# A change to a kernel

A Trainium2 kernel in Tile. Each change is traced through the code before it is run; then its result is given, and at the end why.

## The kernel

This version passes the check below. Parts that the changes do not touch are left out, as marked.

~~~python
from contextlib import ExitStack
from collections import deque
from heapq import heapify, heapreplace
from math import exp
from random import Random
import numpy as np
import concourse.bass as bass
import concourse.tile as tile
from concourse import mybir
F32 = mybir.dt.float32
F32R = mybir.dt.float32r
BF16 = mybir.dt.bfloat16
AF = mybir.ActivationFunctionType
ALU = mybir.AluOpType
AX = mybir.AxisListType
PSUM = bass.MemoryType.PSUM
DRAM = bass.MemoryType.DRAM
P = 128
D = 256
H = 16
C = 16
E = 8
HID = 128
QC = 512
TQ = QC // P
VW = 4 * (C + 1) + 15
EPS = 1e-5
SCALE = 1.0 / 16.0
BIG = 3e38
LEAD0 = 3
LEAD = 6
HORIZON = 46
COMMIT = 10
LATE = 0.01, 0.1, 16
TURNS = 60
NET = 6
BANKS = 7
class Plan:
    class Engine:
        def __init__(self, real, book):
            self.real, self.book = real, book
        def __getattr__(self, name):
            f = getattr(self.real, name)
            def call(*a, **k):
                r = f(*a, **k)
                aps = [x for x in list(a) + list(k.values()) if hasattr(x, "tensor")]
                self.book(name, aps[0], aps[1:], k)
                return r
            return call
    def __init__(self):
        self.clock = dict.fromkeys(("PE", "DVE", "ACT", "POOL", "SP"), 0.0)
        self.ready, self.read, self.before = {}, {}, {}
        self.rings = {}
        self.mode, self.drained, self.group, self.fresh = None, 0.0, [0.0, 0.0], [True, True]
    def wrap(self, key, real):
        return Plan.Engine(real, getattr(self, "book_" + key.lower()))
    def level(self):
        t = max(self.clock.values())
        self.clock = dict.fromkeys(self.clock, t)
        self.group = [t, t]
        for d in self.ready, self.read:
            for k in d:
                d[k] = min(d[k], t)
    def when(self, *tiles):
        return max([self.ready.get(x.tensor.name, 0.0) for x in tiles], default=0.0)
    def opened(self, ring, n, t):
        r = self.rings.setdefault(ring, [])
        if len(r) >= n:
            self.before[t.tensor.name] = r[-n]
        r.append(t.tensor.name)
        return t
    def free(self, ring, n):
        r = self.rings.get(ring, [])
        return self.read.get(r[-n], float("inf")) if len(r) >= n else 0.0
    def waits(self, out, ins, lat):
        w = max([self.ready.get(x.tensor.name, 0.0) + lat for x in ins], default=0.0)
        before = self.before.pop(out.tensor.name, None)
        return w if before is None else max(w, self.read.get(before, 0.0) + 55)
    def run(self, key, out, ins, ns, w, end):
        name = out.tensor.name
        t = max(self.clock[key], w)
        self.clock[key] = t + ns
        for x in ins:
            self.read[x.tensor.name] = max(self.read.get(x.tensor.name, 0.0), t + ns + end)
        self.ready[name] = max(self.ready.get(name, 0.0), t + ns + end)
        return t
# ... lines 87 to 119 left out
    def book_dve(self, name, out, ins, k):
        self.run("DVE", out, ins, 66 + 1.04 * max(x.free_size() for x in [out] + ins), self.waits(out, ins, 40), 85)
    def book_act(self, name, out, ins, k):
        self.run("ACT", out, ins, 20 + 0.875 * out.free_size() + 130 * (len(ins) - 1), self.waits(out, ins, 105), 105)
    def book_pool(self, name, out, ins, k):
        self.run("POOL", out, ins, 180 + 2.1 * out.free_size() + (800 if k or out.free_size() < 8 else 0), self.waits(out, ins, 60), 60)
    def book_sp(self, name, out, ins, k):
        self.run("SP", out, ins, 60, self.waits(out, ins, 100), 2300 + out.size() / 40)
class Ahead:
    def __init__(self):
        self.random = Random(1).random
    def run(self, seq, i, state):
        (pe, g0, g1, drained, f0, f1, mode, dve, act, ban, exps, free, nm, ns, na, no, vfree, ip, idd, late) = state
# ... lines 133 to 268 left out
        def again():
            nonlocal state
            k = 0
            while k < len(later):
                if self.run(later[k:k + 1], 0, state) is not None:
                    state = self.end
                    out.append(later.pop(k))
                    k = 0
                else:
                    k += 1
# ... lines 279 to 292 left out
        def mark(i):
            del marks[i + 1:]
            for k in range(i * step, n - step, step):
                self.run(seq[k:k + step], 0, marks[-1])
                marks.append(self.end)
# ... lines 298 to 300 left out
        for _ in range(turns):
# ... lines 302 to 325 left out
    cols, at, parts = {}, 0, []
    def put(name, a):
        nonlocal at
        a = np.broadcast_to(np.asarray(a, np.float32), (P, np.shape(a)[-1]))
        cols[name] = (at, at + a.shape[1])
        parts.append(a)
        at += a.shape[1]
# ... lines 333 to 347 left out
def pad_array(L):
    pad = np.zeros((32, L), np.float32)
    pad[15] = 1.0
    return pad
def body(tc, B, L, cols, x, wqkv, bqk, wst, bst, bv, wo, bo, wg, w1, w2, w3, sw1, sw2, sw3, ebias, cst, pad, out):
    nc = tc.nc
    plan = Plan()
    V, S, G, T = (plan.wrap(*x) for x in (("DVE", nc.vector), ("ACT", nc.scalar), ("POOL", nc.gpsimd), ("PE", nc.tensor)))
    Q = plan.wrap("SP", nc.sync)
    nchunk = B * L // QC
    NT = B * L // P
    NK = L // P
    NKC = L // QC
    NPER = L // QC
    MXS = 2 * 4 * 2 * NKC // NK
    ctx = ExitStack()
    pool = lambda name, bufs=1, space=None: ctx.enter_context(
        tc.tile_pool(name=name, bufs=bufs, **({"space": space} if space else {})))
    cp = pool("const")
    sb = pool("sb")
    ps_av = pool("ps_av", 1, PSUM)
    first_m = tc.tile_pool(name="first_m", bufs=3, space=PSUM)
    ps_m, ps_b = first_m.__enter__(), None
    dr = pool("dr", 1, DRAM)
    r2 = lambda a: a.rearrange("p a b -> p (a b)")
    def need(kind, ns=0, *tiles, more=0, act=940):
        return kind, ns, tiles, more, act
    def gate(open_):
        return "g", open_, (), 0, 0
    def mtile(name):
        if ps_b is None:
            return plan.opened("m", 3, ps_m.tile([P, 512], F32, tag="m", name=name))
        k = min(range(BANKS), key=lambda k: (plan.free(f"b{k}", 1), k))
        return plan.opened(f"b{k}", 1, ps_b.tile([P, 512], F32, tag=f"b{k}", name=name))
    stile = mtile
    def rows(t, c):
        return t[c * QC:(c + 1) * QC, :].rearrange("(t p) d -> p t d", p=P)
    f4s, f4_dead = [], {""}
    def f4(name, dt=F32):
        f4s.append(name)
        return sb.tile([P, 2, QC], dt, tag="f4", name=name, bufs=3)
    def f4_free(n):
        return all(x in f4_dead for x in ([""] * 3 + f4s)[-3:][:n])
    def hl(name, tag="hp", bufs=2):
        return [sb.tile([P, 2, QC], F32R, tag=tag, name=f"{name}{q}", bufs=bufs) for q in "hl"]
    xin = {}
    def load_x(ch, **kw):
        xin[ch] = sb.tile([P, TQ, D], F32, name=f"x_{ch}", **(kw or dict(tag="x", bufs=2)))
        Q.dma_start(xin[ch], rows(x, ch))
    load_x(0)
    cs = cp.tile([P, cst.shape[1]], F32, tag="cs", name="cs")
    K = {n: cs[:, a:b] for n, (a, b) in cols.items()}
    ident = K["ident"]
    def load_w(src, tag, bufs):
        tmp = sb.tile([P, 2, src.shape[1]], F32, tag=tag, name="wt", bufs=bufs)
        Q.dma_start(tmp, src.rearrange("(t p) n -> p t n", p=P))
        return tmp
    def split(name, tmp, out=None, eng=None):
        h, l = out or [cp.tile([P, 2, tmp.shape[2]], F32R, tag=f"{name}{q}", name=f"{name}{q}") for q in "hl"]
        S.copy(h, tmp)
        (eng or V).tensor_tensor(l, tmp, h.bitcast(F32), ALU.subtract)
        return h, l
    def small(name, src, shape):
        t = cp.tile(shape, F32, tag=name, name=name)
        Q.dma_start(t, src)
        return t
# ... lines 414 to 423 left out
    wob = sb.tile([P, 2, QC], F32, tag="et", name="wob", bufs=6)
# ... lines 425 to 427 left out
    def mm3(o, lhs, rhs, lsl, rsl):
        k = 0
        for t in range(2):
            for a, b in ((0, 0), (0, 1), (1, 0)):
                T.matmul(o, lhs[a][:, t, lsl], rhs[b][:, t, rsl], start=k == 0, stop=k == 5)
                k += 1
    def mm3g(o, lhs, rhs, lsl, rsl):
        k = 0
        for t in range(2):
            for a, b in ((0, 0), (0, 1), (1, 0)):
                T.matmul(o, lhs[a][:, t, lsl], rhs[b][:, t, rsl], start=k == 0, stop=k == 5)
                k += 1
            if t == 0:
                yield need("c2", 705)
    kst = [cp.tile([P, 2, L], F32R, tag=f"kst{i}", name=f"kst{i}") for i in range(2)]
    qst = [cp.tile([P, 2, QC], F32R, tag=f"qst{i}", name=f"qst{i}") for i in range(3)]
    kd = [dr.tile([H, 64, L], F32, tag=f"kd{i}", name=f"kd{i}") for i in range(B)]
    qd = [dr.tile([H, 64, L], F32, tag=f"qd{i}", name=f"qd{i}") for i in range(B)]
    vd = [dr.tile([P, 4, NK, VW], F32, tag=f"vd{i}", name=f"vd{i}") for i in range(B)]
    ad = [dr.tile([H, 32, L], F32, tag=f"ad{i}", name=f"ad{i}") for i in range(B)]
    resd = dr.tile([B * L, D], F32, tag="resd", name="resd")
    nhalf = cp.tile([P, TQ], F32, tag="nhalf", name="nhalf")
    V.memset(nhalf, -0.5)
    def fill_rows(t, r0, h0, h1, tok=slice(0, L)):
        src = pad[r0:r0 + 16, tok]
        Q.dma_start(t[h0:h1, 48:64, tok], src.unsqueeze(0).broadcast_to([h1 - h0, 16, src.shape[1]]))
    def layernorm(X, Y, name):
        st = sb.tile([P, TQ, 6], F32, tag="bnst", name=f"st_{name}", bufs=2)
        mv = sb.tile([P, TQ, 2], F32, tag="bnmv", name=f"mv_{name}", bufs=2)
        rs = sb.tile([P, 2, TQ], F32, tag="bnrs", name=f"rs_{name}", bufs=2)
# ... lines 458 to 470 left out
    def to_channels(src, name, keep=None, fast=False, out=None):
        h, l = out or hl(f"t_{name}")
        if not fast:
            for c in range(2):
                f = keep[:, c, :] if keep is not None else sb.tile([P, QC], F32, tag="qkf", name=f"f_{name}{c}", bufs=2)
                pt = stile(f"pt_{name}{c}")
                for i in range(TQ):
                    T.transpose(pt[:, i * P:(i + 1) * P], src[:, i, c * P:(c + 1) * P], ident)
                S.copy(f, pt)
                G.tensor_copy(h[:, c, :], f)
                G.tensor_tensor(l[:, c, :], f, h[:, c, :].bitcast(F32), ALU.subtract)
                if c == 0:
                    yield need("s1", 436, act=470)
            return h, l
        for c in range(2):
            pt = mtile(f"pt_{name}{c}")
            for i in range(TQ):
                T.transpose(pt[:, i * P:(i + 1) * P], src[:, i, c * P:(c + 1) * P], ident)
            S.copy(keep[:, c, :], pt)
            S.copy(h[:, c, :], pt)
            V.tensor_tensor(l[:, c, :], pt, h[:, c, :].bitcast(F32), ALU.subtract)
            yield
        return h, l
    mark = {}
    xTs = {}
    vts = [cp.tile([P, 4, 2, VW], F32, tag=f"vt{i}", name=f"vt{i}") for i in range(2)]
    for t in vts:
        G.memset(t, 1.0)
    def qk_proj(b, c, m, alloc=None):
# ... lines 500 to 511 left out
        hi = sb.tile([P, QC], F32R, tag="hi", name=f"hi_{n}", bufs=3)
        lo = sb.tile([P, QC], F32R, tag="lo", name=f"lo_{n}", bufs=3)
        f = sb.tile([P, QC], F32, tag="qkf", name=f"qkf_{n}", bufs=2)
        S.activation(f, pp, AF.Identity, bias=b_qk[:, m:m + 1])
        (S.copy if alloc else G.tensor_copy)(hi, f)
        mark["G"] = G.tensor_tensor(lo, f, hi.bitcast(F32), ALU.subtract).ins
# ... lines 518 to 521 left out
    def v_proj(b, c, half, alloc=None):
# ... lines 523 to 526 left out
        for j in range(2):
            i = 2 * half + j
            mm3(pv[:, j * D:(j + 1) * D], xT, w_v, slice(i * P, (i + 1) * P), slice(0, D))
            if not alloc and j == 0:
                yield need("c2", 705)
        if alloc:
            yield
        for j in range(2):
            S.copy(vt[:, :, j, 0:68].rearrange("p g (h c) -> p g h c", c=17)[:, :, :, 0:16],
                   pv[:, j * D:(j + 1) * D].rearrange("p (g h c) -> p g h c", g=4, c=16))
        k0 = c * TQ + 2 * half
        Q.dma_start(vd[b][:, :, k0:k0 + 2, :], vt)
    xls = {}
    def norm(b, c):
        n = f"{b}_{c}"
        xls[b, c] = sb.tile([P, TQ, D], F32, tag="xn" if b == 0 and c % 2 else "xl", name=f"xl_{n}", bufs=1)
        yield from layernorm(xin[b * NPER + c], xls[b, c], f"a{n}")
    def residual(b, c):
        ch = b * NPER + c
        X, xl = xin.pop(ch), xls[b, c]
        for i in range(TQ):
            G.tensor_tensor(X[:, i, :], X[:, i, :], xl[:, i, :], ALU.add)
            if i % 2:
                yield need("p", 1400)
        for i in range(TQ):
            G.tensor_tensor(X[:, i, :], X[:, i, :], b_o, ALU.add)
            if i % 2:
                yield need("p", 1400 if i == 1 else 0)
        Q.dma_start(rows(resd, ch), X)
    normed, turned_x, stored = set(), set((0, c) for c in range(NPER)), set((0, c) for c in range(NPER))
    def prev(b, c, n=1):
        k = b * NPER + c - n
        return k // NPER, k % NPER
    def qkv_first(b, c):
        yield gate(lambda: prev(b, c, 2) in stored)
        load_x(b * NPER + c)
        tok = slice(c * QC, (c + 1) * QC)
        fill_rows(kd[b], 0, 0, H, tok)
        fill_rows(qd[b], 16, 0, H, tok)
        yield gate(lambda: prev(b, c) in stored and prev(b, c) in turned_x)
        yield need("d", 420, xin[b * NPER + c], more=3)
        yield from norm(b, c)
        normed.add((b, c))
        sums.append(store(b, c))
    def store(b, c):
        yield need("p", 1400, xls[b, c])
        yield from residual(b, c)
        stored.add((b, c))
    def qkv(b, c):
        yield gate(lambda: (b, c) in normed)
        yield need("s1", 436, xls[b, c], more=1, act=470)
        xTs[b, c] = yield from to_channels(xls[b, c], f"x{b}_{c}", out=hl(f"t_x{b}_{c}", "hq"))
        turned_x.add((b, c))
        for k, m in enumerate((2, 3, 0, 1)):
            yield need("s2", 705, *xTs[b, c], more=5 - k, act=470 if k < 4 else 660)
            yield from qk_proj(b, c, m)
        for half in range(2):
            yield need("s2", 705, *xTs[b, c], more=1 - half, act=530)
            yield from v_proj(b, c, half)
        del xTs[b, c]
    oh = cp.tile([P, NT, 2, E], BF16, tag="oh", name="oh")
    wgt = cp.tile([P, NT, 2], F32, tag="wgt", name="wgt")
    RN = {b * NPER + c: f"{b}_{c}" for b in range(B) for c in range(NPER)}
    def route(ch, x2T):
        n = f"{ch}"
        r = lambda nm, shape, dt=F32: sb.tile(shape, dt, tag="r_" + nm, name=f"{nm}_{n}", bufs=1)
        yield need("m1", 300, x2T)
# ... lines 594 to 652 left out
    ah = cp.tile([P, 2, HID], F32R, tag="ah", name="ah")
    al = cp.tile([P, 2, HID], F32R, tag="al", name="al")
    abT = cp.tile([P, E, 8], F32, tag="abT", name="abT")
    acc8 = cp.tile([8, D], F32, tag="acc8", name="acc8")
    x8 = cp.tile([P, 2, 8], F32, tag="x8", name="x8")
    def tables():
        with tc.issue_after(mark["G"]):
            G.memset(ah.bitcast(F32), 0.0)
            G.memset(al.bitcast(F32), 0.0)
        aT = sb.tile([P, 2, E, 8], F32, tag="aT8", name="aT8", bufs=1)
        bT = sb.tile([P, E, 8], F32, tag="bT8", name="bT8", bufs=1)
        wes = {}
        def load(e):
            wes[e] = sb.tile([P, 2, 2, HID], F32, tag="x", name=f"we_{e}", bufs=2)
            for q in range(2):
                Q.dma_start(wes[e][:, q], (w1, w3)[q][e].rearrange("(t p) n -> p t n", p=P))
        load(0)
        for e in range(E):
            if e + 1 < E:
                load(e + 1)
            yield need("s1", 450, wes[e])
            pa = stile(f"ta{e}")
            for q in range(2):
                for t in range(2):
                    T.matmul(pa[:, 8 * q:8 * q + 8], wes[e][:, q, t, :], x8[:, t, :], start=t == 0, stop=t == 1)
            S.copy(aT[:, 0, e, :], pa[:, 0:8])
            S.copy(bT[:, e, :], pa[:, 8:16])
        yield need("p", 300, aT, bT)
        G.tensor_copy(aT[:, 1], aT[:, 0])
        G.tensor_tensor(abT, bT, aT[:, 0], ALU.mult)
        yield need("s1", 109, aT)
        pt = stile("tb")
        T.transpose(pt[:, 0:P], aT.rearrange("p d e j -> p (d e j)"), ident)
        for d in range(2):
            r0 = 64 * d
            S.copy(ah[r0:r0 + 64, d, :], pt[r0:r0 + 64, 0:P])
            V.tensor_tensor(al[r0:r0 + 64, d, :], pt[r0:r0 + 64, 0:P], ah[r0:r0 + 64, d, :].bitcast(F32), ALU.subtract)
        yield need("p")
    NR = 2 * NT
    NR0 = NR - 2 * TQ
    of = oh.rearrange("p t s e -> p (t s) e")
    wf = wgt.rearrange("p t s -> p (t s)")
    M = {}
    def moe_first():
        yield gate(lambda: not side)
        cs_ = sb.tile([P, 2, E], F32, tag="m_cs", name="m_cs", bufs=1)
        wsq = sb.tile([P, NR], F32, tag="m_wsq", name="m_wsq", bufs=1)
        oj = sb.tile([P, NR, E], F32, tag="xl", name="m_oj", bufs=1)
        M.update(cs=cs_, wsq=wsq, oj=oj)
        yield need("d", 2000)
        moe_rows(0, NR0, 0)
        yield need("p")
    def moe_rows(r0, r1, k):
        cs_, wsq, oj = M["cs"], M["wsq"], M["oj"]
        V.tensor_reduce(cs_[:, k, :], of[:, r0:r1, :].rearrange("p r e -> p e r"), AX.X, ALU.add)
        G.tensor_tensor(wsq[:, r0:r1], wf[:, r0:r1], wf[:, r0:r1], ALU.mult)
        G.tensor_tensor(oj[:, r0:r1, :], of[:, r0:r1, :], wsq[:, r0:r1].unsqueeze(2).broadcast_to([P, r1 - r0, E]), ALU.mult)
    def moe():
        moe_rows(NR0, NR, 1)
        cs_, oj = M["cs"], M["oj"]
        pc = mtile("m_pc")
        for k in range(2):
            T.matmul(pc[0:E, 0:P], cs_[:, k, :], K["ones"], start=k == 0, stop=k == 1)
        tot = sb.tile([E, P], F32, tag="mr", name="m_tot", bufs=2)
        V.tensor_copy(tot, pc[0:E, 0:P])
        cum = mtile("m_cum")
        T.matmul(cum[:, 0:E + 1], tot, K["below"][0:E, :], start=True, stop=True)
        ge = sb.tile([P, NR, E + 1], BF16, tag="vst", name="m_ge", bufs=2)
        oe = sb.tile([P, NR, E], BF16, tag="hq", name="m_oe", bufs=2)
        gb = sb.tile([P, E, 32], F32, tag="qkf", name="m_gb", bufs=2)
        G.memset(gb, 0.0)
        w_2 = []
        pg = ps_av.tile([P, QC], F32, tag="av", name="pg")
        GR = 8
        NG = NR // GR
        ows, oTs, ths = {}, {}, {}
        def ranges(r0, r1):
            n = r1 - r0
            V.tensor_tensor(ge[:, r0:r1], K["rows"][:, r0:r1].unsqueeze(2).broadcast_to([P, n, E + 1]),
                            cum[:, 0:E + 1].unsqueeze(1).broadcast_to([P, n, E + 1]), ALU.is_ge)
            V.tensor_tensor(oe[:, r0:r1], ge[:, r0:r1, 0:E], ge[:, r0:r1, 1:E + 1], ALU.subtract)
        def pick(g):
            sl = slice(g * GR, (g + 1) * GR)
            ob = sb.tile([P, GR, E, 8], BF16, tag="x", name=f"ob_{g}", bufs=2)
            ow = ows[g] = sb.tile([P, GR, E, 8], F32, tag="lo", name=f"ow_{g}", bufs=3)
            ee = oe[:, sl, :].unsqueeze(3).broadcast_to([P, GR, E, 8])
            V.tensor_tensor(ob, ee, of[:, sl, :].unsqueeze(2).broadcast_to([P, GR, E, 8]), ALU.mult)
            G.tensor_tensor(ow, ee, oj[:, sl, :].unsqueeze(2).broadcast_to([P, GR, E, 8]), ALU.mult)
            pt = mtile(f"mo_{g}")
            obf = ob.rearrange("p r e j -> p (r e j)")
            for q in range(GR // 2):
                T.matmul(pt[:, q * P:(q + 1) * P], obf[:, q * P:(q + 1) * P], identb, start=True, stop=True)
            oT = oTs[g] = sb.tile([P, GR // 2, P], F32R, tag="hi", name=f"oT_{g}", bufs=3)
            V.tensor_copy(r2(oT), pt)
        def hidden(g):
# ... lines 748 to 752 left out
            th = ths[g] = sb.tile([P, GR, HID], F32, tag="et", name=f"mth_{g}", bufs=6)
            r0 = g * GR
            for q in range(4):
                S.activation(th[:, q, :], pu[0][:, q * HID:(q + 1) * HID], AF.Sigmoid, scale=wf[:, r0 + q:r0 + q + 1])
            V.tensor_tensor(th[:, 4:8, :], pu[1].rearrange("p (q h) -> p q h", q=4),
                            wf[:, r0 + 4:r0 + 8].unsqueeze(2).broadcast_to([P, 4, HID]), ALU.mult)
            S.activation(r2(th[:, 4:8, :]), r2(th[:, 4:8, :]), AF.Sigmoid)
        def gather(g):
            th, ow = ths.pop(g), ows.pop(g)
            for q in range(GR):
                k = 64 * (q % 2)
                T.matmul(pg[k:k + 64, 0:HID], ow[:, q].rearrange("p e j -> p (e j)"), th[:, q, :],
                         start=g == 0 and q < 2, stop=g == NG - 1 and q >= GR - 2, tile_position=(0, k))
        STEP = 4
        for g in range(NG + 2):
            if g % STEP == 0 and g < NG:
                ranges(g * GR, min(NR, (g + STEP) * GR))
            if g < NG:
                pick(g)
            if 1 <= g <= NG:
                hidden(g - 1)
            if g >= 2:
                gather(g - 2)
            if g == NG // 2:
                for h in range(2):
                    w_2.append(f4(f"w2_{h}").rearrange("p t (e n) -> p (t e) n", n=D))
                    Q.dma_start(w_2[h], w2[4 * h:4 * h + 4].rearrange("e p n -> p e n"))
            yield
        sg = sb.tile([P, HID], F32, tag="mr", name="m_sg", bufs=2)
        V.tensor_copy(sg, pg[:, 0:HID])
        ph = mtile("m_ph")
        T.matmul(ph[:, 0:64], sg, K["pair"], start=True, stop=True)
        V.tensor_tensor(gb[:, :, 0:8], ph[:, 0:64].rearrange("p (e j) -> p e j", e=E), abT, ALU.mult)
        pr = mtile("m_pr")
        for e in range(E):
            k = 32 * (e % 4)
            T.matmul(pr[k:k + 32, 0:D], gb[:, e, :], w_2[e // 4][:, e % 4, :], start=e < 4, stop=e >= 4, tile_position=(0, k))
        s4 = sb.tile([P, D], F32, tag="qkf", name="m_s4", bufs=2)
# ... lines 791 to 797 left out
    def post_first(b, c, nh=H):
# ... lines 799 to 802 left out
        s1 = sb.tile([P, w], F32, tag="s1", name=f"s1_{n}", bufs=1)[0:nh * QC // w, :]
# ... lines 804 to 810 left out
        rd = dr.tile([H * QC], F32, tag="rd", name=f"rd_{n}", bufs=2)
# ... lines 812 to 820 left out
    def halves(b, c, ahl):
        yield gate(lambda: (b, c) in scaled)
        aT, parts = scaled.pop((b, c))
        yield need("p", 5200, aT)
        for t, np_ in parts:
            G.tensor_copy(ahl[0][0:np_, t, :], aT[0:np_, t, :])
            G.tensor_tensor(ahl[1][0:np_, t, :], aT[0:np_, t, :], ahl[0][0:np_, t, :].bitcast(F32), ALU.subtract)
        f4_dead.add(f"aT_{b}_{c}")
    def post_a(b, c, ahl=None, space=None):
        ch = b * NPER + c
        n = f"{b}_{c}"
        fast = ahl is not None
        R = sb.tile([P, TQ, D], F32, tag="r", name=f"res_{n}", bufs=1)
        Q.dma_start(R, rows(resd, ch))
        if not fast:
            ahl = hl(f"at_{n}")
            yield from halves(b, c, ahl)
            yield need("m2", 705, *ahl, R, more=1)
        x1 = sb.tile([P, TQ, D], F32, tag="x1", name=f"x1_{n}", bufs=2)
        for half in range(2):
            po = mtile(f"po_{n}_{half}")
            for j in range(2):
                i = 2 * half + j
                mm3(po[:, j * D:(j + 1) * D], ahl, W["w_o"], slice(i * P, (i + 1) * P), slice(0, D))
                if j == 0 and not fast:
                    yield need("c2", 705)
            V.tensor_tensor(r2(x1[:, 2 * half:2 * half + 2, :]), po, r2(R[:, 2 * half:2 * half + 2, :]), ALU.add)
            yield need("d", 420, x1) if half else need("m2", 705)
        x2 = sb.tile([P, TQ, D], F32, tag="xn", name=f"x2_{n}", bufs=1)
        yield from layernorm(x1, x2, f"b{n}")
        yield gate(lambda: f4_free(1))
        yield need("s1", 436, x2, more=1, act=470)
        x2T = f4(f"x2T_{n}")
        x2hl = yield from to_channels(x2, f"x2{n}", keep=x2T, fast=fast, out=space)
        return ch, n, x1, x2T, x2hl
    last = {}
    def post_last():
        last["ahl"] = hl("at_last")
        yield from halves(B - 1, NPER - 1, last["ahl"])
    def last_heads(ao):
        pt = mtile("lh0")
        for i in range(TQ):
            T.transpose(pt[:, i * P:(i + 1) * P], ao[:, i * P:(i + 1) * P], ident)
        p4 = pt.rearrange("p (t h w) -> p t h w", t=TQ, w=32)
        rc = sb.tile([P, TQ, 4], F32, tag="rc", name="rc", bufs=1)
        at = sb.tile([P, TQ, P], F32, tag="qkf", name="lh_at", bufs=2)
        G.memset(at, 0.0)
        V.reciprocal(rc, p4[:, :, :, 16])
        V.tensor_tensor(at[:, :, 64:].rearrange("p t (h c) -> p t h c", c=16), p4[:, :, :, 0:16],
                        rc.unsqueeze(3).broadcast_to([P, TQ, 4, 16]), ALU.mult)
        pt = mtile("lh1")
        for i in range(TQ):
            T.transpose(pt[:, i * P:(i + 1) * P], at[:, i, :], ident)
        h, l = last["ahl"]
        S.copy(h[64:, 1, :], pt[64:, :])
        V.tensor_tensor(l[64:, 1, :], pt[64:, :], h[64:, 1, :].bitcast(F32), ALU.subtract)
    def write(ch, x1):
        if ch == 0:
            S.copy(acc8, x1[0:8, 0, :])
            Q.dma_start(out[8:P, :], x1[8:P, 0, :])
            Q.dma_start(out[P:QC, :].rearrange("(t p) d -> p t d", p=P), x1[:, 1:, :])
        else:
            Q.dma_start(rows(out, ch), x1)
    def shared(ch, n, x1, x2T, x2hl):
        yield gate(lambda: f4_free(1))
        yield need("s2", 705, *x2hl, more=3)
        hT = f4(f"hT_{n}")
        ths = []
        for m in range(2):
            pa = stile(f"pa_{n}_{m}")
            yield from mm3g(pa, W["s_1"], x2hl, slice(m * P, (m + 1) * P), slice(0, QC))
            th = sb.tile([P, QC], F32, tag="sth", name=f"th_{n}_{m}", bufs=2)
            sg = sb.tile([P, QC], F32, tag="lo", name=f"sg_{n}_{m}", bufs=3)
            S.activation(th, pa, AF.Tanh, scale=0.5)
            S.copy(sg, pa)
            G.tensor_tensor(th, th, K["ones"][:, 0:1].broadcast_to([P, QC]), ALU.add)
            G.tensor_tensor(th, th, sg, ALU.mult)
            ths.append(th)
            yield need("s2", 705, more=2 - 2 * m)
            pb = stile(f"pb_{n}_{m}")
            yield from mm3g(pb, W["s_3"], x2hl, slice(m * P, (m + 1) * P), slice(0, QC))
            S.mul(hT[:, m, :], pb, 0.5)
            G.tensor_tensor(hT[:, m, :], hT[:, m, :], th, ALU.mult)
            if m == 0:
                yield need("s2", 705, more=1)
        yield need("p", 4600, hT)
        hhl = hl(f"hT_{n}")
        G.tensor_copy(r2(hhl[0]), r2(hT))
        G.tensor_tensor(r2(hhl[1]), r2(hT), r2(hhl[0]).bitcast(F32), ALU.subtract)
        f4_dead.add(f"hT_{n}")
        for half in range(2):
            yield need("m2", 705, *hhl, more=1 - half)
            pd = mtile(f"pd_{n}_{half}")
            for j in range(2):
                i = 2 * half + j
                mm3(pd[:, j * D:(j + 1) * D], hhl, W["s_2"], slice(i * P, (i + 1) * P), slice(0, D))
                if j == 0:
                    yield need("c2", 705)
            xv = r2(x1[:, 2 * half:2 * half + 2, :])
            V.tensor_tensor(xv, pd, xv, ALU.add)
        write(ch, x1)
    def post_b(ch, n, x1, x2T, x2hl, rt, eng=G, hhl=None):
        hT = f4(f"hT_{n}")
        hhl = hhl or hl(f"hT_{n}")
        for m in range(2):
            pa = mtile(f"pa_{n}_{m}")
            mm3(pa, W["s_1"], x2hl, slice(m * P, (m + 1) * P), slice(0, QC))
            th = sb.tile([P, QC], F32, tag="sth", name=f"th_{n}_{m}", bufs=2)
            S.activation(th, pa, AF.Tanh, scale=0.5)
            if eng is G:
                yield
            if eng is None:
                S.copy(hT[:, m, :], pa)
                G.tensor_tensor(th, th, K["ones"][:, 0:1].broadcast_to([P, QC]), ALU.add)
                G.tensor_tensor(th, th, hT[:, m, :], ALU.mult)
            else:
                V.scalar_tensor_tensor(th, th, 1.0, pa, ALU.add, ALU.mult)
            yield
            next(rt, None)
            yield
            pb = mtile(f"pb_{n}_{m}")
            mm3(pb, W["s_3"], x2hl, slice(m * P, (m + 1) * P), slice(0, QC))
            if eng is None:
                S.mul(hT[:, m, :], pb, 0.5)
                G.tensor_tensor(hT[:, m, :], hT[:, m, :], th, ALU.mult)
            else:
                V.scalar_tensor_tensor(hT[:, m, :], pb, 0.5, th, ALU.mult, ALU.mult)
            S.copy(hhl[0][:, m, :], hT[:, m, :])
            (eng or G).tensor_tensor(hhl[1][:, m, :], hT[:, m, :], hhl[0][:, m, :].bitcast(F32), ALU.subtract)
            yield
            next(rt, None)
            yield
        yield
        for half in range(2):
            pd = mtile(f"pd_{n}_{half}")
            for j in range(2):
                i = 2 * half + j
                mm3(pd[:, j * D:(j + 1) * D], hhl, W["s_2"], slice(i * P, (i + 1) * P), slice(0, D))
            xv = r2(x1[:, 2 * half:2 * half + 2, :])
            V.tensor_tensor(xv, pd, xv, ALU.add)
            yield
        write(ch, x1)
    def spare(i):
        t = kst[1 - kslot[kset[-1]]][:, i // 2, (i % 2) * 2 * QC:(i % 2 + 1) * 2 * QC]
        return t.rearrange("p (t n) -> p t n", t=2)
    def post(b, c):
        p = yield from post_a(b, c)
        ch, x2T = p[0], p[3]
        if ch == 0:
            G.tensor_copy(x8, x2T[:, :, 0:8])
            if B == 1:
                queue.append(tables())
        side.append(route(ch, x2T))
        yield from shared(*p)
    def finish():
        def front():
            p = last["q"] = yield from post_a(B - 1, NPER - 1, last["ahl"], (spare(0), spare(1)))
            yield from route(p[0], p[3])
            yield from moe()
        def behind():
            while "q" not in last:
                yield
            yield from post_b(*last["q"], iter(()), None)
        live = [front(), behind()]
        while live:
            for g in list(live):
                try:
                    next(g)
                except StopIteration:
                    live.remove(g)
    queue, posts, side, norms, sums, firsts = (deque() for _ in range(6))
    done = {}
    posted = []
    todo = [8, 0]
    first_need = need("p")
    wants = {}
    units = [(b, g, c) for b in range(B - 1) for g in range(4) for c in range(NPER)]
    units += [(B - 1, g, c) for g in (3, 2, 1, 0) for c in range(NPER - 1)] + [(B - 1, g, NPER - 1) for g in range(4)]
    fresh = [u == 0 or units[u][:2] != units[u - 1][:2] for u in range(len(units))]
    kset = np.cumsum(fresh) - 1
    kslot = [int(k % 2) for k in range(kset[-1] + 1)]
# ... lines 1002 to 1004 left out
    def kq(u, p):
        s = kslot[kset[u]]
        if s == 2:
            return lambda r0, r1, k0, k1: spare_k[k0 // QC][r0:r1, p, k0 % QC:k0 % QC + k1 - k0], qst[u % 3][:, p, :]
        return lambda r0, r1, k0, k1: kst[s][r0:r1, p, k0:k1], qst[u % 3][:, p, :]
    def load_unit(u):
        b, g, c = units[u]
        if fresh[u] and u != len(units) - 3:
            src = kd[b][4 * g:4 * g + 4].rearrange("(p h) r n -> (h r) p n", p=2)
            if kslot[kset[u]] == 2:
                spare_k.extend(hl("k_hq", "hq"))
                spare_k.extend(sb.tile([P, 2, QC], F32R, tag="x", name=f"k_x{i}", bufs=2) for i in range(2))
                for i in range(4):
# ... lines 1018 to 1022 left out
    def load_v(u):
        b, g, c = units[u]
        if fresh[u]:
            vst[kset[u]] = sb.tile([P, NK, VW], F32, tag="vst", name=f"vst_{kset[u]}", bufs=2)
            mark["D"] = Q.dma_start(vst[kset[u]], vd[b][:, g]).ins
    turned = set()
    mms = [cp.tile([P, 32], F32R, tag=f"mm{i}", name=f"mm{i}") for i in range(2)]
# ... lines 1030 to 1032 left out
    def mx_stream():
        for u in range(len(units)):
            ms = sb.tile([P, 4, TQ, NKC], F32, tag="ms", name=f"ms_{u}", bufs=2)
# ... lines 1036 to 1052 left out
    def finish_mx(u, ms):
        mm = mms[u % 2]
        V.tensor_reduce(mm[:, 0:4 * TQ], ms.rearrange("p h q k -> p (h q) k"), AX.X, ALU.max, negate=True)
        mt = sb.tile([P, 32], F32, tag="mt", name=f"mt_{u}", bufs=2)
        V.transpose(mt, mm.bitcast(F32))
        to = qst[u % 3].bitcast(F32).rearrange("(j r) p (a n) -> j r p a n", j=2, n=P)[:, 63]
        for b in range(4):
            Q.dma_start(to[:, :, :, 32 * b:32 * b + 32], mt[32 * b:32 * b + 4 * TQ])
        turned.add(u)
    def finish_unit(u, av):
# ... lines 1063 to 1065 left out
        def out_():
            ao = sb.tile([P, QC], F32, tag="ao", name=f"ao_{u}", bufs=1)
# ... lines 1068 to 1081 left out
    ps_p = tc.tile_pool(name="ps_p", bufs=4, space=PSUM)
    ps_p4 = ps_p.__enter__()
    def alloc(name):
        return ps_p4.tile([P, 512], F32, tag="p", name=name)
    def run(gen):
        for _ in gen:
            pass
    def stack(c, q, p, dst):
        n = f"{q}{c}{p}"
        ps = alloc(f"sk_{n}")
        mm3(ps, first[q], xTs[0, c], slice(p * P, (p + 1) * P), slice(0, QC))
        yield
        f = sb.tile([P, QC], F32, tag="qkf", name=f"sf_{n}", bufs=2)
        hi = sb.tile([P, QC], F32R, tag="hi", name=f"sh_{n}", bufs=3)
        S.activation(f, ps, AF.Identity, bias=b_st[:, 2 * q + p:2 * q + p + 1])
        S.copy(hi, f)
        yield
        V.scalar_tensor_tensor(dst, hi.bitcast(F32), b_st[:, 4 + q:5 + q], f, ALU.mult, ALU.add)
    def key_stack(c, p):
        return stack(c, 0, p, kst[0][:, p, c * QC:(c + 1) * QC])
    def parts_of(name, tmp):
        t = sb.tile([P, 2, 2, D], F32R, tag="et", name=name, bufs=6)
        return split(name, tmp, (t[:, 0], t[:, 1]))
    def turn_half(c, half):
# ... lines 1106 to 1115 left out
        else:
            f = sb.tile([P, QC], F32, tag="lo", name=f"f_x0_{c}{half}", bufs=3)
            S.copy(f, pt)
            G.tensor_tensor(l, f, h.bitcast(F32), ALU.subtract)
    def bias_o():
        pb0 = alloc("bo")
        for t in range(2):
            T.matmul(pb0[:, :D], wob[:, t, D:D + P], wob[:, t, 0:D], start=t == 0, stop=t == 1)
        yield
        V.tensor_tensor(b_o, pb0[:, :D], b_o, ALU.add)
    def spread_q():
        for p in range(2):
            for j in range(2):
                r = slice(64 * j, 64 * j + 64)
                S.copy(qz[p][r, j, :], qst[0][r, p, :].bitcast(F32))
                yield
    def steps(gen, n=1):
        for _ in range(n):
            next(gen, None)
    def weave(*jobs):
        for k in range(16):
            next(mxs)
            for gen, at in jobs:
                if k in at:
                    next(gen, None)
        for gen, at in jobs:
            run(gen)
# ... lines 1143 to 1158 left out
    W = {}
    ENG = mybir.EngineType
    ordered = tc.manual_schedule(engines={ENG.Activation})
    ordered.__enter__()
    with tc.manual_schedule(engines={ENG.PE, ENG.DVE, ENG.Pool}):
        for i in range(2):
            qz.append(sb.tile([P, 2, QC], F32R, tag="et", name=f"qz{i}", bufs=6))
# ... lines 1166 to 1168 left out
        th = [turn_half(0, h) for h in range(2)]
# ... lines 1170 to 1172 left out
        w_v = cp.tile([P, 2, D], F32R, tag="w_vh", name="w_vh"), cp.tile([P, 2, D], F32R, tag="w_vl", name="w_vl")
# ... lines 1174 to 1176 left out
        for _ in range(2):
# ... lines 1178 to 1217 left out
    ps_b = pool("ps_b", 1, PSUM)
    def rest():
        for c, m in [(c, m) for m in (1, 3) for c in range(4)]:
            yield need("s2", 705, *xTs[0, c], more=3 - c, act=470)
            yield from qk_proj(0, c, m)
        for c in range(4):
            del xTs[0, c]
    def fill(i, h0, h1):
        with tc.issue_after(mark["D"]):
            fill_rows(kd[i], 0, h0, h1)
            fill_rows(qd[i], 16, h0, h1)
        yield need("p")
    def setup():
        G.memset(w_g, 0.0)
        G.tensor_copy(identb, ident)
        Q.dma_start(w_g[:, :, 0:E], wg.rearrange("(t p) n -> p t n", p=P))
        Q.dma_start(e_b, ebias.partition_broadcast(P))
        for n, src in (("w_o", wo), ("s_1", sw1), ("s_3", sw3), ("s_2", sw2)):
            t = load_w(src, "sth", 2)
            yield need("a", 530, t)
            W[n] = split(n, t, eng=G)
        with tc.issue_after(mark["D"]):
            fill_rows(kd[0], 0, 0, 4)
    w_g = cp.tile([P, 2, 32], F32, tag="w_g", name="w_g")
    e_b = cp.tile([P, E], F32, tag="e_b", name="e_b")
    identb = cp.tile([P, P], BF16, tag="identb", name="identb")
    INF = float("inf")
    NS = len(units) * NK
    nm, ns, na = (NK + LEAD0) * MXS, 0, 0
    NM = NS * MXS
    loaded, valued = {0, 1}, {0}
    es, et_free = {}, {}
    av = None
    nqkv = {}
    def enter(u):
        b, g, c = units[u]
        if u == 1:
            posts.append(setup())
        if u == 4 * NPER * (B - 1) - 8:
            queue.append(tables())
            todo[0] += 9
    def loads():
        u, kt = ns // (4 * NK), ns // 4 % NK
        v = len(loaded)
        if v < len(units) and (v < u + 2 or v == u + 2 and kt >= 4):
            b, g, _ = units[v]
            w = max([k for k in range(v) if kset[k] != kset[v] and kslot[kset[k]] == kslot[kset[v]]], default=-1)
            if w < u and (nqkv[b] if b else others if g > 1 else None) not in queue:
                load_unit(v)
                loaded.add(v)
        if kt >= NK // 2 and u + 1 < len(units) and u + 1 not in valued:
            load_v(u + 1)
            valued.add(u + 1)
    def do_m():
        nonlocal nm
        nm += 1
        next(mxs)
    def do_s():
        nonlocal ns
        u, kt, p, j = ns // (4 * NK), ns // 4 % NK, ns // 2 % 2, ns % 2
        if ns % (4 * NK) == 0:
            enter(u)
        kt_, qt_ = kq(u, p)
        st = stile(f"st_{u}_{kt}_{p}{j}")
        T.matmul(st, kt_(64 * j, 64 * j + 64, kt * P, (kt + 1) * P), qt_[64 * j:64 * j + 64, :], start=True, stop=True)
        if j == 0:
            es[ns // 2] = plan.opened("e", NET, sb.tile([P, 2, QC], F32, tag="et", name=f"et_{u}_{kt}_{p}", bufs=NET))
        et = es[ns // 2]
# ... lines 1286 to 1288 left out
    def do_a():
        nonlocal na, av
        u, kt = na // NK, na % NK
        if kt == 0:
            av = plan.opened("v", 1, ps_av.tile([P, QC], F32, tag="av", name=f"av_{u}"))
# ... lines 1294 to 1303 left out
    def step(jobs):
        g = jobs[0]
        if wants.get(id(g), first_need)[0] in ("m1", "m2", "s1", "s2"):
            todo[jobs is not queue] -= 1
        try:
            wants[id(g)] = next(g) or first_need
        except StopIteration:
            wants.pop(id(g), None)
            jobs.popleft()
    def heads():
        for jobs in (side, sums, norms, firsts) + ((queue, posts) if due() > 0.5 * rate() else (posts, queue)):
            if jobs:
                yield wants.get(id(jobs[0]), first_need), (lambda jobs=jobs: step(jobs))
# ... lines 1317 to 1330 left out
    def heavy(kinds, late=0):
        t = plan.clock["PE"]
        for n, go in heads():
            if n[0][0] in kinds and plan.when(*n[2]) <= (max(t, plan.clock["DVE"]) if n[0] == "d" else t) + late:
                return n, go
    def lights():
        while True:
            go, _ = light()
            if not go:
                return
            go()
    def do_p():
        nonlocal owed
        x = heavy("ms", 400)
        if not x:
            return
        x[1]()
        owed -= 1
        if x[0][0][1] == "2":
            lights()
            heavy("c", INF)[1]()
# ... lines 1352 to 1400 left out
    def rate():
        done = made / NK
        r = (sum(todo) + 12 * max(0, nchunk - 1 - len(posted)) + len(units) - done) / max(0.5, len(units) - SPARE - done)
        return max(r / NK, due())
    def due():
        done = made / NK
        return max([(todo[0] - 32 * (B - 1 - b) + 16 * b - SOON - done) / max(1.0, 16 * b - SOON - done)
                    for b in range(1, B) if nqkv[b] in queue], default=0.0) / NK
# ... lines 1409 to 1411 left out
        m_max, _, _, blocks, pieces = search.limits
# ... lines 1413 to 1443 left out
    LAG, SOON, SPARE = 2, 2.5, 1.5
# ... lines 1445 to 1456 left out
        for _ in fill(0, h, 2 * h):
            pass
    plan.level()
    with tc.manual_schedule(engines={ENG.PE, ENG.DVE, ENG.Pool}):
# ... lines 1461 to 1489 left out
        step(next(r for r in rows_ if r and (wants.get(id(r[0]), first_need)[0] != "g" or wants[id(r[0])][1]())))
    ao = sb.tile([P, QC], F32, tag="ao", name="ao_last", bufs=1)
# ... lines 1492 to 1495 left out
def stack_bias(b):
    t = np.zeros((2, 2, 2, 4, 16), np.float32)
    for q, b0 in enumerate((256, 0)):
        t[q, :, :, 0:3] = b[b0:b0 + 64].reshape(2, 2, 1, 16)
    t[0, :, :, 3, 15] = 1.0
    r = np.arange(P) % 64 // 16
    return np.concatenate([t.reshape(4, P).T] + [-(r == k)[:, None].astype(np.float32) for k in (2, 1)], 1)
def stack_weights(w):
    t = np.zeros((2, 4, 4, 16, D), np.float32)
    for q, b0 in enumerate((256, 0)):
        t[q, :, 0:3] = w[b0:b0 + 64].reshape(4, 1, 16, D)
    return t.reshape(2, D, D).transpose(0, 2, 1)
# ... lines 1508 to 1531 left out
def kernel(**inputs):
# ... lines 1533 to 1535 left out
    B, L, _ = inputs["L0_attn_x"].shape
    a, cols = _layout(inputs, B, L)
    nc = bacc.Bacc("TRN2", target_bir_lowering=False, num_devices=1)
    args = {n: nc.dram_tensor(n, v.shape, mybir.dt.from_np(v.dtype), kind="ExternalInput").ap() for n, v in a.items()}
    out = nc.dram_tensor("out", (B * L, D), F32, kind="ExternalOutput").ap()
# ... lines 1541 to 1545 left out
~~~

## The check

Each version is built for the chip and then run in the instruction-level simulator with its race detector on. The run must end, and the outputs must be finite and agree with the reference within bounds. A version can fail by a data race, a semaphore race, a deadlock, NaN or inf, wrong values, a read of memory that it has not written, or a refusal by the build. The simulator fills memory that was never written with NaN and refuses most reads of bytes that still belong to an earlier tile. Tile gives a tile its slot at its first write; tiles of one tag take their slots in the order in which the code first writes them, while other ready work may be reordered; a deadlock over slots is found when the kernel is built.

## Change 1, to the kernel above

~~~diff
--- before.py
+++ after.py
@@ -33,6 +33,7 @@
 COMMIT = 10
 LATE = 0.01, 0.1, 16
 TURNS = 60
+WARM = 1.5
 NET = 6
 BANKS = 7
 class Plan:
@@ -558,7 +559,7 @@
         k = b * NPER + c - n
         return k // NPER, k % NPER
     def qkv_first(b, c):
-        yield gate(lambda: prev(b, c, 2) in stored)
+        yield gate(lambda: prev(b, c, 2) in stored and ns > 4 * NK * WARM)
         load_x(b * NPER + c)
         tok = slice(c * QC, (c + 1) * QC)
         fill_rows(kd[b], 0, 0, H, tok)
@@ -765,6 +766,7 @@
                          start=g == 0 and q < 2, stop=g == NG - 1 and q >= GR - 2, tile_position=(0, k))
         STEP = 4
         for g in range(NG + 2):
+            last["at"] = g
             if g % STEP == 0 and g < NG:
                 ranges(g * GR, min(NR, (g + STEP) * GR))
             if g < NG:
@@ -853,7 +855,7 @@
         x2T = f4(f"x2T_{n}")
         x2hl = yield from to_channels(x2, f"x2{n}", keep=x2T, fast=fast, out=space)
         return ch, n, x1, x2T, x2hl
-    last = {}
+    last = {"at": -1}
     def post_last():
         last["ahl"] = hl("at_last")
         yield from halves(B - 1, NPER - 1, last["ahl"])
@@ -919,38 +921,31 @@
             xv = r2(x1[:, 2 * half:2 * half + 2, :])
             V.tensor_tensor(xv, pd, xv, ALU.add)
         write(ch, x1)
-    def post_b(ch, n, x1, x2T, x2hl, rt, eng=G, hhl=None):
-        hT = f4(f"hT_{n}")
-        hhl = hhl or hl(f"hT_{n}")
+    def post_b(ch, n, x1, x2T, x2hl):
+        hT, hhl = f4(f"hT_{n}"), hl(f"hT_{n}")
+        g2 = sb.tile([P, 2, QC], F32, tag="et", name=f"g2_{n}", bufs=6)
+        ths = [sb.tile([P, QC], F32, tag="sth", name=f"th_{n}_{m}", bufs=2) for m in range(2)]
         for m in range(2):
             pa = mtile(f"pa_{n}_{m}")
             mm3(pa, W["s_1"], x2hl, slice(m * P, (m + 1) * P), slice(0, QC))
-            th = sb.tile([P, QC], F32, tag="sth", name=f"th_{n}_{m}", bufs=2)
-            S.activation(th, pa, AF.Tanh, scale=0.5)
-            if eng is G:
-                yield
-            if eng is None:
-                S.copy(hT[:, m, :], pa)
-                G.tensor_tensor(th, th, K["ones"][:, 0:1].broadcast_to([P, QC]), ALU.add)
-                G.tensor_tensor(th, th, hT[:, m, :], ALU.mult)
-            else:
-                V.scalar_tensor_tensor(th, th, 1.0, pa, ALU.add, ALU.mult)
-            yield
-            next(rt, None)
+            S.activation(ths[m], pa, AF.Tanh, scale=0.5)
+            S.copy(hT[:, m, :], pa)
             yield
             pb = mtile(f"pb_{n}_{m}")
             mm3(pb, W["s_3"], x2hl, slice(m * P, (m + 1) * P), slice(0, QC))
-            if eng is None:
-                S.mul(hT[:, m, :], pb, 0.5)
-                G.tensor_tensor(hT[:, m, :], hT[:, m, :], th, ALU.mult)
-            else:
-                V.scalar_tensor_tensor(hT[:, m, :], pb, 0.5, th, ALU.mult, ALU.mult)
-            S.copy(hhl[0][:, m, :], hT[:, m, :])
-            (eng or G).tensor_tensor(hhl[1][:, m, :], hT[:, m, :], hhl[0][:, m, :].bitcast(F32), ALU.subtract)
+            S.mul(g2[:, m, :], pb, 0.5)
             yield
-            next(rt, None)
+        while last["at"] < 0:
             yield
-        yield
+        for m in range(2):
+            G.tensor_tensor(ths[m], ths[m], K["ones"][:, 0:1].broadcast_to([P, QC]), ALU.add)
+            G.tensor_tensor(ths[m], ths[m], hT[:, m, :], ALU.mult)
+            G.tensor_tensor(g2[:, m, :], g2[:, m, :], ths[m], ALU.mult)
+            S.copy(hhl[0][:, m, :], g2[:, m, :])
+            G.tensor_tensor(hhl[1][:, m, :], g2[:, m, :], hhl[0][:, m, :].bitcast(F32), ALU.subtract)
+            yield
+        while last["at"] < 3:
+            yield
         for half in range(2):
             pd = mtile(f"pd_{n}_{half}")
             for j in range(2):
@@ -980,14 +975,15 @@
         def behind():
             while "q" not in last:
                 yield
-            yield from post_b(*last["q"], iter(()), None)
+            yield from post_b(*last["q"])
         live = [front(), behind()]
-        while live:
-            for g in list(live):
-                try:
-                    next(g)
-                except StopIteration:
-                    live.remove(g)
+        with tc.manual_schedule(engines={ENG.Pool, ENG.DVE, ENG.PE, ENG.Activation}):
+            while live:
+                for g in list(live):
+                    try:
+                        next(g)
+                    except StopIteration:
+                        live.remove(g)
     queue, posts, side, norms, sums, firsts = (deque() for _ in range(6))
     done = {}
     posted = []
@@ -1251,7 +1247,7 @@
     nqkv = {}
     def enter(u):
         b, g, c = units[u]
-        if u == 1:
+        if u == 2:
             posts.append(setup())
         if u == 4 * NPER * (B - 1) - 8:
             queue.append(tables())
~~~

### Trace

1. Hunks, in order.
 - `WARM = 1.5`: a constant.
 - `qkv_first` gate: adds `ns > 4 * NK * WARM`. This delays `load_x` (tag `x`) and two `fill_rows` on `kd[b]`, `qd[b]`.
 - `moe`: adds `last["at"] = g` at the top of each trip. `last` starts as `{"at": -1}`.
 - `post_b`: new signature. It adds `g2` (tag `et`, 6 bufs, F32 [P,2,512]), takes both `sth` tiles up front, and uses `hT` (tag `f4`) as the copy of `pa`. The GPSIMD work moves behind `last["at"] >= 0`, and `pd` behind `last["at"] >= 3`.
 - `finish`: the call drops two arguments. The whole loop now runs under `tc.manual_schedule(engines={ENG.Pool, ENG.DVE, ENG.PE, ENG.Activation})`.
 - `enter`: `setup()` is queued at `u == 2`, not 1.

2. Gate. Does the lambda read an unbound `ns`? `ns` is a local of `body`, set in `nm, ns, na = (NK + LEAD0) * MXS, 0, 0`, and `do_s` changes it through `nonlocal`. The printed evaluations of gates come after that line. The code that queues `qkv_first` is partly left out. With `NK` = 16 (L = 2048, from the four `spare_k` chunks of 512) the bound is 96, which is one and a half units. `ns` grows regardless of this gate, so it opens. Closed as far as the lines show.

3. `setup` at unit 2. It writes `W`, `w_g`, `e_b`, `identb`. Who reads them first? `post_a` and `route` for chunk (0,0), which need all four groups of heads; in the order of `units`, group 3 begins at u = 12. The write comes ten units earlier. `kd[0]` heads 0 to 3 belong to group 0, whose first unit's keys are built by `key_stack` into `kst[0]`. No printed read is moved ahead of its write.

4. `post_b` values. Old: th = (tanh+1)·pa, then hT = 0.5·pb·th. New: `S.copy(hT[:, m, :], pa)`, `S.mul(g2[:, m, :], pb, 0.5)`, then ths = (ths+1)·hT and g2 = g2·ths. `hhl` is split from `g2`. The product is the same, in the order of the old `eng is None` branch. GPSIMD operands `ths`, `hT`, `g2`, `hhl` and `K["ones"]` are all SBUF, which the Trainium skill's PSUM page requires, as GPSIMD cannot reach PSUM; `pa` and `pb` are read by ScalarE. Every byte of `hT` and `g2` is written for m = 0 and 1 before the GPSIMD loop. Values hold.

5. Slots of the new tiles. `sth` has 2 bufs and two tiles, first written in order m = 0, m = 1. `hp`: `at_last` holds two slots, last read by the `po` matmuls in `post_a`, before `hhl` is written. `et`: `g2` is one of six; `mth_g` needs about two at once. `f4` order is `x2T`, `hT`, `w2_0`, `w2_1`; `w2_1` can need the slot of `x2T`, whose readers in `route` come before `moe`. Nothing is short here.

6. The waits on `last["at"]`. `front` runs `moe` after `route`, and its trips set `at` to 0, 1, ..., `NG+1`. `behind` only yields while waiting, so tracing goes on. The value 3 is reached for any NG of at least 2. The Python loop ends.

7. The manual schedule fixes program order on PE, DVE, Pool and ACT, where the scheduler could reorder before (the printed outer `ordered` covers Activation). Nesting with `ordered` on Activation: its exit is in lines left out, so nothing is concluded. The question is then whether any instruction waits for a PSUM slot freed only by an instruction later in the fixed order. `mtile` takes the tag `b{k}` with the smallest `plan.free(f"b{k}", 1)`, which is the time of the last read booked so far, not of the last read to come. Tags have one buffer, 7 banks; `ps_av` has the eighth.

8. Which PSUM tile in `moe` lives long? `cum = mtile("m_cum")`. It is read in `ranges`, called when `g % STEP == 0 and g < NG`, with STEP = 4. NG = NR / 8 = 2·NT / 8 = 4·B for L = 2048. For B = 1, NG = 4 and only g = 0 reads it. For B = 2, NG = 8 and g = 4 reads it again. The input shapes are not printed, but `qkv_first`, whose gate this change tunes, handles batches after 0 (`stored` already contains all (0, c)), so B of at least 2 is the case at hand.

9. Bank choices after `ranges(0, ...)`, when the booked last read of `cum` is that DVE time.
 - g = 0: `pick` takes one `mtile`, evacuated by `V.tensor_copy(r2(oT), pt)`: allocation 1.
 - g = 1: `pick` takes one, `hidden(0)` takes `pu[0]` and `pu[1]`: allocations 2 to 4. The `pu` lines are left out, but each is a [P,512] F32 tile, and with `pg` holding the `av` bank, 512 floats have room only in the seven `b` banks.
 - g = 2: `pick` is 5, `hidden(1)` is 6 and 7.
 The first five have later booked reads than `cum`, since they follow it on DVE or depend on a DVE copy that does; the sixth has no read booked yet, so `plan.free` gives `inf` for its bank. The other six banks start with older reads, so by allocation 7 the least recently read bank is that of `cum`. If `behind` takes further tiles, this is reached sooner. g = 3 brings three more, still before `ranges` at g = 4.

10. The consequence. The matmul into `pu[1]` of `hidden(1)` takes the single-buffer tag of `cum`, so on PE it waits for the release of `cum`, which depends on all its accessors, the `ge` write of `ranges` at g = 4 among them. On DVE, in program order, `V.tensor_tensor(th[:, 4:8, :], pu[1]...)` at g = 2 precedes `ranges` at g = 4, and waits for that PE matmul. So PE waits for DVE's later instruction and DVE waits for PE: a cycle.

11. Why does the version before survive the same choice? There `finish` had no fixed DVE order of its own: each later `ranges` needs only `K["rows"]`, `cum`, and its own rows of `ge` and `oe`, so DVE may run them early and free the bank. The new `with` takes that freedom away. A later tile taking the bank early in code order is therefore harmless before and fatal now.

12. Remaining places. `pd` waits for `at >= 3`: half 0 is emitted after trip 3, half 1 after trip 4; `hhl` is complete by then. `pg` accumulates in its own bank throughout.

13. Weighing: values and new tiles hold. The fault met first is the slot cycle between `cum`'s bank and the ordered PE and DVE streams, found when the kernel is built. It depends on B of at least 2 and on `hidden` using the `b` banks, both well supported. The forecast is a deadlock.

Verdict before the run: it deadlocks (chance of passing: 14 in 100).

### Result

The version deadlocked.

~~~text
DeadlockException: Deadlock detected!
Tile mu_11_37947 (needed by I-37952, InstMatmult from kernel.py::46) is waiting for a slot of tag 'b6' of pool 'ps_b' (bufs=1); all of that tag's slots are held by m_cum_37877.
Tile ow_3_37972 (needed by I-37974, InstTensorTensor from kernel.py::46) is waiting for a slot of tag 'lo' of pool 'sb' (bufs=3); all of that tag's slots are held by ow_0_37887, ow_1_37903, ow_2_37936.
If the tiles on a line above must be live at the same time, raise bufs= for their tag or give some of them another tag.
  line 1537, in kernel: with tile.TileContext(nc) as tc:
~~~

## Trying a fix

Steps 8 to 11 found it: `mu_11_37947` is the second `hidden(1)` tile and waits for the only `b6` slot, held by `m_cum_37877` until the last `ranges`. `ow_3_37972` waits behind it, since `gather(0)`, which frees `ow_0_37887`, follows that matmul on PE.

~~~diff
--- before.py
+++ after.py
@@ -719,4 +719,6 @@
         cum = mtile("m_cum")
         T.matmul(cum[:, 0:E + 1], tot, K["below"][0:E, :], start=True, stop=True)
+        cums = sb.tile([P, E + 1], F32, tag="mr", name="m_cums", bufs=2)
+        V.tensor_copy(cums, cum[:, 0:E + 1])
         ge = sb.tile([P, NR, E + 1], BF16, tag="vst", name="m_ge", bufs=2)
         oe = sb.tile([P, NR, E], BF16, tag="hq", name="m_oe", bufs=2)
@@ -731,5 +733,5 @@
             n = r1 - r0
             V.tensor_tensor(ge[:, r0:r1], K["rows"][:, r0:r1].unsqueeze(2).broadcast_to([P, n, E + 1]),
-                            cum[:, 0:E + 1].unsqueeze(1).broadcast_to([P, n, E + 1]), ALU.is_ge)
+                            cums[:, 0:E + 1].unsqueeze(1).broadcast_to([P, n, E + 1]), ALU.is_ge)
             V.tensor_tensor(oe[:, r0:r1], ge[:, r0:r1, 0:E], ge[:, r0:r1, 1:E + 1], ALU.subtract)
         def pick(g):
~~~

The bank of `cum` is now released after one copy placed before every `pick`, so all `ranges` calls read SBUF and no later bank user waits on them. The F32 copy keeps the values. Tag `mr` keeps 2 slots and its size: `m_tot` is dead before `m_sg` needs its slot. The risk left is another slot cycle in the fixed order, in `gather`, the tail or left-out lines, that this one hid; passing is more likely. Chance of passing: 77 in 100.

The patched version passed the check.

The pass confirms that ending `cum`'s last read before the first `pick` removes the cycle, and that the third `mr` tile fits. It does not test the WARM and `setup` hunks alone, and the patched version was not run on a chip. The patch cures the fault for the check: the fixed order and the change stay whole, at the price of one more DVE copy in `moe`. No other printed place needs the same mend.

## Why change 1 failed

The rule that decides the case is Tile's: a tile gives up its slot only after all its accessors, so in a fixed order the last reader must not stand behind work that waits for that slot. The passing kernel has the same `cum` lines; likely its `finish`, without the new `tc.manual_schedule(...)`, left DVE free to take the later `ranges` early.

On a chip. The build stops while the instructions are being ordered, so no program exists and nothing reaches a chip.

The trace in hindsight. Steps 8 to 10 decided it and hold: NG = 4·B and the count of seven tiles up to the second one of `hidden(1)` recompute.

The runs settle two doubts. A later `ranges` exists, since no other printed line reads `cum` and the patched version, which moves only that read, passes; so B is at least 2. The left-out `pu` lines do use the `b` banks, which step 9 inferred. Step 11, on the version before, rests on inference: the call of `finish` is left out. The `ow_3` wait was not foreseen; it is a consequence.

To carry over. When a change fixes the order of PE and DVE around code that picks one-buffer PSUM tags by booked reads, list each tile's last reader in code order. For each tile taken before that reader that can be given its bank, check that the reader does not stand behind work that waits for the new tile, directly or through another engine.
